# A change to a kernel

A Trainium2 kernel in Tile. Each change is traced through the code before it is run; then its result is given, and at the end why.

## The inputs

From the reference program:

~~~python
kernel_name = 'mk_hybrid_d1_jaxref_r4_fc7ed8'
~~~

The reference program's inputs, by name, type and shape:

~~~text
L0_attn_a_query: float32 [2, 1024, 512]
L0_attn_a_Wq: float32 [512, 512]
L0_attn_a_Wk: float32 [512, 512]
L0_attn_a_Wv: float32 [512, 512]
L0_attn_a_Wout: float32 [512, 512]
L0_attn_a_lambda_q1: float32 [16]
L0_attn_a_lambda_k1: float32 [16]
L0_attn_a_lambda_q2: float32 [16]
L0_attn_a_lambda_k2: float32 [16]
L0_attn_a_rms_weight: float32 [32]
L0_attn_b_ln_w: float32 [512]
L0_attn_b_ln_b: float32 [512]
L0_attn_b_W_in: float32 [512, 1536]
L0_attn_b_b_in: float32 [1536]
L0_attn_b_W_out: float32 [512, 512]
L0_attn_b_b_out: float32 [512]
L0_ffn_router_w: float32 [8, 512]
L0_ffn_down_w: float32 [8, 16, 512]
L0_ffn_up_w: float32 [8, 512, 16]
~~~

## The kernel

This version passes the check below. Parts that the changes do not touch are left out, as marked.

~~~python
import math
from contextlib import ExitStack
from inspect import isgeneratorfunction
import numpy as np
import concourse.bass as bass
import concourse.tile as tile
from concourse import mybir
from concourse.masks import make_identity
from concourse._compat import with_exitstack
F32 = mybir.dt.float32
AF = mybir.ActivationFunctionType
ALU = mybir.AluOpType
AX = mybir.AxisListType
PSUM = bass.MemoryType.PSUM
P = 128
NB, T, E = 2, 1024, 512
NT = NB * T
JT = T // P
NTILE = NT // P
EC = E // P
NH, HD = 16, 16
NQ = 4
NE, NI = 8, 16
LAMBDA_INIT = 0.8 - 0.6 * math.exp(-0.3 * 12)
EPS = 1e-5
NEG = -1e30
def constants():
    f = np.float32
    t = np.arange(T, dtype=f)
    def tiled(a):
        return np.ascontiguousarray(a.reshape(JT, P, -1).transpose(1, 0, 2).reshape(P, -1))
# ... lines 32 to 42 left out
    tri = np.tile(np.tril(np.ones((NE, NE), f), -1).reshape(1, -1), (P, 1))
    return {"c_rope_a": rope_a, "c_rope_b": rope_b, "c_filt": filt_k, "c_tri": tri}
@with_exitstack
def hybrid_layer_kernel(ctx: ExitStack, tc: tile.TileContext, i: dict, out: bass.AP):
# ... lines 47 to 49 left out
    const = ctx.enter_context(tc.tile_pool(name="const", bufs=1))
    stat = ctx.enter_context(tc.tile_pool(name="stat", bufs=4))
    x_dram = i["query"].rearrange("b (j p) e -> p (b j) e", p=P)
    out_v = out.rearrange("b (j p) e -> p (b j) e", p=P)
    ident = const.tile([P, P], F32, tag="ident", name="ident")
    make_identity(nc, ident)
    def rsqrt(v, n, key):
        return rsqrt_step(v, rsqrt_tables(v, n, key), n, key)
    def rsqrt_tables(v, n, key):
        r0 = stat.tile([P, n], F32, tag=f"r0_{n}", name=f"r0_{key}")
        nc.scalar.activation(r0, v, AF.Ln)
        nc.scalar.activation(r0, r0, AF.Exp, scale=-0.5)
        return r0
    def rsqrt_step(v, r0, n, key):
        t = stat.tile([P, n], F32, tag=f"rt_{n}", name=f"rt_{key}")
        nc.vector.scalar_tensor_tensor(t, v, -0.5, r0, ALU.mult, ALU.mult)
        nc.vector.tensor_mul(t, t, r0)
        r = stat.tile([P, n], F32, tag=f"rr_{n}", name=f"rr_{key}")
        nc.vector.scalar_tensor_tensor(r, t, 1.5, r0, ALU.add, ALU.mult)
        return r
    def norm_stats(srcs, key):
        n = len(srcs)
        mv = stat.tile([P, n, 2], F32, tag=f"mv_{n}", name=f"mv_{key}")
        for k, s in enumerate(srcs):
            st = stat.tile([P, 6], F32, tag="bnst", name=f"bn_{key}_{k}")
            nc.vector.bn_stats(st, s)
            nc.vector.bn_aggr(mv[:, k, :], st)
        v = stat.tile([P, n], F32, tag=f"var_{n}", name=f"var_{key}")
        nc.vector.tensor_scalar_add(v, mv[:, :, 1], EPS)
        return mv, rsqrt(v, n, key)
    def normalize(dst, src, mv, rstd, k):
        nc.vector.tensor_scalar(
            dst, src, mv[:, k, 0:1], rstd[:, k : k + 1], ALU.subtract, ALU.mult
        )
    PLACE = [2, 7, 6, 5, 4, 3, 1, 0]
    late = ctx.enter_context(ExitStack())
    with ExitStack() as sa:
        keep = sa.enter_context(tc.tile_pool(name="keep", bufs=1))
        a_sb = [keep.tile([P, JT, E], F32, tag=f"a{b}", name=f"a_{b}") for b in range(NB)]
        wrms = keep.tile([P, 1], F32, tag="wrms", name="wrms")
        neg_lam = keep.tile([P, 1], F32, tag="neg_lam", name="neg_lam")
        with ExitStack() as sp:
            early = ExitStack()
            wa = early.enter_context(tc.tile_pool(name="wa", bufs=1, side="right"))
            proj = early.enter_context(tc.tile_pool(name="proj", bufs=2, side="right"))
            big = sp.enter_context(tc.tile_pool(name="big", bufs=1))
            tally = sp.enter_context(tc.tile_pool(name="tally", bufs=2))
            work = sp.enter_context(tc.tile_pool(name="work", bufs=2))
            ps_s = sp.enter_context(tc.tile_pool(name="ps_s", bufs=3, space=PSUM))
            ps_m = sp.enter_context(tc.tile_pool(name="ps_m", bufs=2, space=PSUM))
            def misc(name):
                return ps_m.tile([P, 512], F32, tag="misc", name=name)
            def spare(name):
                return ps_s.tile([P, 2, 512], F32, tag="s", name=name)[:, 0, :]
            xin = {}
            def load_x(n):
                xin[n] = proj.tile([P, E], F32, tag="xin", name=f"xin_{n}", bufs=4)
                nc.sync.dma_start(xin[n], x_dram[:, n, :])
            for n in range(4):
                load_x(n)
            rope_a = wa.tile([P, 3, JT, HD // 2], F32, tag="rope_a", name="rope_a_sb")
            nc.sync.dma_start(rope_a, i["c_rope_a"].rearrange("p (s j f) -> p s j f", s=3, j=JT))
            wqkv = wa.tile([P, EC, NQ, 384], F32, tag="wqkv", name="wqkv")
# ... lines 113 to 123 left out
            lam_in = wa.tile([P, 4, HD], F32, tag="lam_in", name="lam_in")
            for k, name in enumerate(("lambda_q1", "lambda_q2", "lambda_k1", "lambda_k2")):
                nc.sync.dma_start(lam_in[:, k, :], i[name].partition_broadcast(P))
            wdr = const.tile([P, EC, P + NE], F32, tag="wdr", name="wdr_sb")
            nc.sync.dma_start(wdr, i["w_dr"].rearrange("(c p) f -> p c f", p=P))
            wup = const.tile([P, E], F32, tag="wup", name="wup_sb")
            nc.sync.dma_start(wup, i["w_up"])
            tri = const.tile([P, NE, NE], F32, tag="tri", name="tri_sb")
            nc.sync.dma_start(tri, i["c_tri"].rearrange("p (e f) -> p e f", e=NE))
            mask = big.tile([P, T], F32, tag="mask", name="mask")
            nc.gpsimd.memset(mask, 0.0)
            nc.gpsimd.affine_select(
                out=mask[:, T - P : T],
                in_=mask[:, T - P : T],
# ... lines 138 to 144 left out
            for k in range(2):
                qp = wa.tile([P, 16, 32], F32, tag=f"qkpad{k}", name=f"qkpad{k}")
                nc.gpsimd.memset(qp, 0.0)
                qkpads.append(qp)
            vals = [big.tile([P, JT, P], F32, tag=f"v{k}", name=f"v{k}") for k in range(3)]
            lp = wa.tile([P, 2, HD], F32, tag="lp", name="lp")
            nc.vector.tensor_mul(lp, lam_in[:, 0:2, :], lam_in[:, 2:4, :])
            ls = wa.tile([P, 2], F32, tag="ls", name="ls")
# ... lines 153 to 158 left out
            xnT = {}
            def norm(b, g):
                xs = [xin[b * JT + 2 * g + k] for k in range(2)]
                mv, rstd = norm_stats(xs, f"a{b}_{g}")
                for k in range(2):
                    normalize(xs[k], xs[k], mv, rstd, k)
            def spread(b, j, bank):
                if j == 0:
                    xnT[b] = wa.tile([P, EC, T], F32, tag="xnT", name=f"xnT_{b}")
                xt = xin[b * JT + j]
                tp = bank(f"xnTp_{b}_{j}")
                for c in range(EC):
                    nc.tensor.transpose(tp[:, c * P : (c + 1) * P], xt[:, c * P : (c + 1) * P], ident)
                yield
                nc.scalar.copy(xnT[b][:, :, j * P : (j + 1) * P], tp.rearrange("p (c q) -> p c q", c=EC))
            qkT = {}
            COS, SIN, NSIN = range(3)
            def project(b, qt, j, bank, lo=0, hi=384):
# ... lines 177 to 191 left out
                raw = proj.tile([P, 16, HD // 2, 2], F32, tag="raw", name=f"raw_{key}")
# ... lines 193 to 196 left out
                rb = proj.tile([P, 16, HD // 2, 2], F32, tag="rb", name=f"rb_{key}")
# ... lines 198 to 205 left out
            def turn(b, qt, j, bank):
                if j == 0:
                    qkT[b, qt] = big.tile([P, 2, 2, T], F32, tag="qkT", name=f"qkT_{b}_{qt}", bufs=2)
                tp = bank(f"qkTp_{b}_{qt}_{j}")
                qp = qkpads[j % 2]
                for c in range(4):
                    nc.tensor.transpose(
                        tp[:, c * P : (c + 1) * P],
                        qp[:, 4 * c : 4 * c + 4, :].rearrange("p g f -> p (g f)"),
                        ident,
                    )
                yield
                nc.scalar.copy(
                    qkT[b, qt][:, :, :, j * P : (j + 1) * P], tp.rearrange("p (s k q) -> p s k q", s=2, k=2)
                )
            def entry(h, j):
                return 2 * PLACE[j] + h
            PHASES = []
# ... lines 224 to 227 left out
            NP = len(PHASES)
            units = [(b, qt, blk) for b in range(NB) for qt in range(NQ) for blk in range(2)]
            NU = len(units)
# ... lines 231 to 233 left out
            SYNC = mybir.DependencyInfo(mybir.DependencyClass.Sync, mybir.DependencyReason.DATA)
            def scores(n, ph):
# ... lines 236 to 238 left out
                if ph == 0:
                    least[n] = tally.tile([P, 16, 2], F32, tag="least", name=f"least_{n}")
                    sums[n] = [
                        tally.tile([P, 16], F32, tag=f"sums{mm}", name=f"sums{mm}_{n}") for mm in range(2)
                    ]
                key = f"{n}_{ph}"
                s = [ps_s.tile([P, T], F32, tag="s", name=f"s{mm}_{key}") for mm in range(2)]
                ps = [
                    work.tile([P, T], F32, tag=f"p{mm}", name=f"p{mm}_{key}", bufs=(4, 2)[mm])
# ... lines 248 to 250 left out
                for h, j in rows:
                    w = P * (j + 1)
                    spans.append((at, w, entry(h, j)))
                    for s0 in range(0, w, 512):
                        pieces.append((s0, h, j, at + s0, min(512, w - s0)))
                    at += w
                assert at == T
                second, relay = [], None
                first = sorted(p for p in pieces if not p[0])
                for mm, (s0, h, j, c0, w) in [(mm, p) for mm in range(2) for p in first] + [
                    (mm, p) for p in pieces if p[0] for mm in range(2)
                ]:
                    if s0 and len(rows) > 1 and relay is None:
                        relay = nc.sync.nop()
                        for ins in second:
                            tc.add_manual_dep(relay.ins, ins, SYNC, reason="one bank, two heads")
                    r0 = 64 * h + 32 * mm
                    ins = nc.tensor.matmul(
                        s[mm][:, c0 : c0 + w],
                        t[r0 : r0 + HD, 0, blk, j * P : (j + 1) * P],
                        t[r0 : r0 + HD, 1, blk, s0 : s0 + w],
                        start=True,
                        stop=True,
                    )
                    if relay is not None:
                        tc.add_manual_dep(ins.ins, relay.ins.name, SYNC, reason="one bank, two heads")
                    elif c0 >= 512:
                        second.append(ins.ins.name)
                held[n, ph] = s, ps, spans
            def exponentials(n, ph, mm):
                s, ps, spans = held[n, ph]
                for c0, w, e in spans:
                    low = least[n][:, e, mm : mm + 1]
                    sv = s[mm][:, c0 : c0 + w]
                    nc.vector.tensor_tensor_reduce(
                        sv, sv, mask[:, T - w : T], -(HD**-0.5), 3.0e38, ALU.add, ALU.min, low
                    )
                for c0, w, e in spans:
                    low = least[n][:, e, mm : mm + 1]
                    sv = s[mm][:, c0 : c0 + w]
                    nc.scalar.activation(
                        ps[mm][:, c0 : c0 + w],
                        sv,
                        AF.Exp,
                        bias=low,
                        scale=-1.0,
                        accum_out=sums[n][mm][:, e : e + 1],
                    )
            def join(n, ph):
# ... lines 300 to 304 left out
                ratio = tally.tile([P, 2], F32, tag="ratio", name=f"ratio_{key}", bufs=4)
# ... lines 306 to 308 left out
                for k, (c0, w, _) in enumerate(spans):
# ... lines 310 to 316 left out
                    )
                weights[n, ph] = ps[0]
            def transpose(n, ph, half):
                if half == 0:
                    dt = work.tile([P, JT, P], F32, tag="dt", name=f"dt_{n}_{ph}", bufs=7)
                    k = 0
                    for h, j in PHASES[ph]:
                        for kk in range(j + 1):
                            turned[n, h, j, kk] = (dt, k)
                            k += 1
                    weights[n, ph] = (weights[n, ph], dt)
                d, dt = weights[n, ph]
                tp = misc(f"dtp_{n}_{ph}_{half}")
                for k in range(4):
                    c0 = 512 * half + k * P
                    nc.tensor.transpose(tp[:, k * P : (k + 1) * P], d[:, c0 : c0 + P], ident)
                yield
                nc.scalar.copy(dt[:, 4 * half : 4 * half + 4, :], tp.rearrange("p (k q) -> p k q", k=4))
            PARTS = [
# ... lines 336 to 347 left out
            def weigh(n, part):
# ... lines 349 to 366 left out
                oT = work.tile([P, 3 * P], F32, tag="oT", name=f"oT_{n}_{part}")
                nc.scalar.copy(oT[:, 0:full], po[:, 0:full])
                nc.scalar.copy(oT[64:P, full : full + P], po[64:P, full : full + P])
                turned[n, part] = oT
            def finish(n, part):
                oT = turned[n, part]
                tp = misc(f"oTp_{n}_{part}")
                full = P * (part + 1)
                for c0 in range(0, full, P):
                    nc.tensor.transpose(tp[:, c0 : c0 + P], oT[:, c0 : c0 + P], ident)
                nc.tensor.transpose(tp[:, full : full + 64], oT[64:P, full : full + P], ident[64:P, 64:P])
                turned[n, part] = tp
                yield
            def place(n, part):
                b, qt, blk = units[n]
                tp = turned[n, part]
                lo, hi, _ = PARTS[part]
                rec = tally.tile([P, 5, 2], F32, tag="rec", name=f"rec_{n}_{part}")[:, 0 : hi - lo, :]
                nc.vector.reciprocal(rec, sums[n][0][:, 2 * lo : 2 * hi].rearrange("p (r h) -> p r h", h=2))
                col = 32 * (4 * qt + 2 * blk)
                nc.vector.tensor_mul(
                    a_sb[b][:, lo:hi, col : col + 64].rearrange("p r (h f) -> p r h f", h=2),
                    tp[:, 0 : 64 * (hi - lo)].rearrange("p (r h f) -> p r h f", h=2, f=32),
                    rec[:, :, :, None].to_broadcast([P, hi - lo, 2, 32]),
                )
            small, large, front = {}, {}, {}
            def at(which, t, what, *args):
                which.setdefault(t, []).append((what, args))
            def do(which, t):
                for what, args in which.pop(t, ()):
                    finished(what(*args))
            def finished(piece):
                for _ in piece or ():
                    pass
            for n in range(NU):
                t = n * NP
                nxt = n // 2 + 1
                if nxt < NB * NQ:
                    b, qt = divmod(nxt, NQ)
                    for k, (t_in, t_turn, t_v) in enumerate(((0, 3, 3), (1, 4, 6), (4, 6, 6), (5, 8, 8))):
                        j = 4 * (n % 2) + k
                        if qt == 0:
                            if j % 2 == 0:
                                for q in range(2):
                                    at(large, t + t_in - 8 + q, load_x, b * JT + j + q)
                                at(large, t + t_in - 4, norm, b, j // 2)
                            at(small, t + t_in - 1, spread, b, j, misc)
                        at(large, t + t_in, project, b, qt, j, misc, 0, 256)
                        at(large, t + t_v, project, b, qt, j, misc, 256, 384)
                        at(small, t + t_turn, turn, b, qt, j, misc)
                for h, (t_sum, t_end) in enumerate(((7, 8), (NP + 2, NP + 3))):
                    at(large, t + t_sum, weigh, n, h)
                    at(small, t + t_end, finish, n, h)
                    at(large, t + t_end, place, n, h)
            mix = {}
            def mix_filter(k, half):
                if half == 0:
                    mix["y", k] = mixt.tile([P, E], F32, tag="y", name=f"y_{k}", bufs=2)
                y = misc(f"yp_{k}_{half}")[:, 0:256]
                cols = slice(256 * half, 256 * half + 256)
                for kk in range(JT):
                    nc.tensor.matmul(
                        y,
                        filt[:, (k - kk) % JT, :],
                        a_sb[0][:, PLACE[kk], cols],
                        start=(kk == 0),
                        stop=(kk == JT - 1),
                    )
                mix["yp", k, half] = y
                yield
            def mix_copy(k, half):
                nc.scalar.copy(mix["y", k][:, 256 * half : 256 * half + 256], mix.pop(("yp", k, half)))
                if half == 1:
                    sq = mix["sq", k] = mixt.tile([P, E], F32, tag="sq", name=f"ysq_{k}", bufs=1)
                    nc.gpsimd.tensor_mul(sq, mix["y", k], mix["y", k])
            def mix_sum(k):
                ms = mix["ms", k] = stat.tile([P, NH], F32, tag="ms", name=f"yms_{k}")
                nc.vector.tensor_reduce(
                    ms, mix.pop(("sq", k)).rearrange("p (h f) -> p h f", h=NH), AX.X, ALU.add
                )
                nc.vector.tensor_scalar(ms, ms, 1.0 / (2 * HD), EPS, ALU.mult, ALU.add)
            def mix_tables(k):
                mix["r0", k] = rsqrt_tables(mix["ms", k], NH, f"y{k}")
            def mix_scale(k):
                r = rsqrt_step(mix.pop(("ms", k)), mix.pop(("r0", k)), NH, f"y{k}")
                yn = mix["yn", k] = mixt.tile([P, E], F32, tag="yn", name=f"yn_a{k}", bufs=1)
                nc.gpsimd.tensor_mul(
                    yn.rearrange("p (h f) -> p h f", h=NH),
                    mix.pop(("y", k)).rearrange("p (h f) -> p h f", h=NH),
                    r[:, :, None].to_broadcast([P, NH, 2 * HD]),
                )
            def mix_turn(k):
                tp = misc(f"ytp_{k}")
                yn = mix.pop(("yn", k))
                for c in range(EC):
                    nc.tensor.transpose(tp[:, c * P : (c + 1) * P], yn[:, c * P : (c + 1) * P], ident)
                yield
                yT = mix["yT", k] = mixt.tile([P, EC, P], F32, tag="yT", name=f"yT_a{k}", bufs=1)
                nc.scalar.copy(yT, tp.rearrange("p (c q) -> p c q", c=EC))
            def mix_project(k, half):
                z = misc(f"zp_{k}_{half}")[:, 0:256]
                for c in range(EC):
                    nc.tensor.matmul(
                        z,
                        mix["yT", k][:, c, :],
                        wout[:, c, 256 * half : 256 * half + 256],
                        start=(c == 0),
                        stop=(c == EC - 1),
                    )
                mix["z", k, half] = z
                yield
            def mix_add(k, half):
                xv = x_sb[:, k, 256 * half : 256 * half + 256]
                nc.vector.tensor_add(xv, xv, mix.pop(("z", k, half)))
            for k in range(JT):
                t = (NU - 2) * NP + 2 + 2 * k
                for half in range(2):
                    at(large, t + half, mix_filter, k, half)
                    at(front, t + half + 1, mix_copy, k, half)
                    at(large, t + 4 + half, mix_project, k, half)
                    at(front, t + 5 + half, mix_add, k, half)
                at(large, t + 2, mix_sum, k)
# ... lines 489 to 492 left out
            with tc.manual_schedule(engines=ordered):
# ... lines 494 to 497 left out
                for j in range(JT + 1):
                    if j < JT:
                        finished(project(0, 0, j, spare))
                    if j >= 1:
                        finished(turn(0, 0, j - 1, spare))
                for t in range(NU * NP + 5):
                    now, last, old = (divmod(t - k, NP) if 0 <= t - k < NU * NP else None for k in range(3))
                    do(front, t)
                    lead = small.pop(t, [])
                    rest = large.pop(t, [])
                    turns = [transpose(*old, half) for half in range(2)] if old else []
                    begun = []
                    def begin(what, args):
                        piece = what(*args)
                        if piece is not None:
                            next(piece)
                            begun.append(piece)
# ... lines 515 to 528 left out
                    for what, args in lead:
                        piece = what(*args)
                        if piece is not None:
                            next(piece)
                            smalls.append(piece)
                    if now:
                        exponentials(*now, 0)
                    for piece in turns + smalls:
                        finished(piece)
                    if now:
                        exponentials(*now, 1)
                    if last:
                        join(*last)
                    for piece in begun:
                        finished(piece)
                    for what, args in rest:
                        finished(what(*args))
                    if t == (NU - 2) * NP:
                        early.close()
                        xpool = late.enter_context(
                            tc.tile_pool(name="xpool", bufs=1, side="right", reuse_waits="tile")
                        )
                        x_sb = xpool.tile([P, NTILE, E], F32, tag="x", name="x_sb")
                        mixw = sa.enter_context(
                            tc.tile_pool(name="mixw", bufs=1, side="right", reuse_waits="tile")
                        )
                        filt = mixw.tile([P, JT, P], F32, tag="filt", name="filt_sb")
                        nc.sync.dma_start(filt, i["c_filt"].rearrange("p (d q) -> p d q", d=JT))
                        wout = mixw.tile([P, EC, E], F32, tag="wout", name="wout_sb")
                        nc.sync.dma_start(wout, i["Wout"].rearrange("(c p) f -> p c f", p=P))
                        for g in range(4):
                            nc.sync.dma_start(x_sb[:, 4 * g : 4 * g + 4, :], x_dram[:, 4 * g : 4 * g + 4, :])
                        for c in range(EC):
                            nc.gpsimd.tensor_scalar_mul(wout[:, c, :], wout[:, c, :], wrms)
                        mixt = sp.enter_context(
                            tc.tile_pool(name="mixt", bufs=1, side="right", reuse_waits="tile")
                        )
                assert not small and not large and not front
        with ExitStack() as sb:
            wb = sb.enter_context(tc.tile_pool(name="wb", bufs=1, reuse_waits="tile"))
            work = sb.enter_context(tc.tile_pool(name="workb", bufs=2, reuse_waits="tile"))
            ps_w = sb.enter_context(tc.tile_pool(name="ps_w", bufs=6, space=PSUM))
            ps_t = sb.enter_context(tc.tile_pool(name="ps_t", bufs=2, space=PSUM))
            def load_b(name, src, shape):
                t = wb.tile(shape, F32, tag=name, name=f"{name}_sb")
                nc.sync.dma_start(t, src)
                return t
            win = wb.tile([P, EC, 3 * E], F32, tag="win", name="win_sb")
# ... lines 577 to 584 left out
            bias = wb.tile([P, 3 * E], F32, tag="bias", name="bias_sb")
            nc.sync.dma_start(bias, i["b_in"].partition_broadcast(P))
            bout = wb.tile([P, E], F32, tag="bout", name="bout_sb")
            nc.sync.dma_start(bout, i["b_out"].partition_broadcast(P))
            one = wb.tile([P, 1], F32, tag="one", name="one")
            nc.gpsimd.memset(one, 1.0)
            def wide(name):
                return ps_w.tile([P, 512], F32, tag="wide", name=name)
            def w2k(name, tag, bufs=2):
                return work.tile([P, E], F32, tag=tag, name=name, bufs=bufs)
            def transposes(src, key):
                tp = ps_t.tile([P, 512], F32, tag="tp", name=f"tp_{key}")
                for c in range(EC):
                    nc.tensor.transpose(tp[:, c * P : (c + 1) * P], src[:, c * P : (c + 1) * P], ident)
                return tp.rearrange("p (c q) -> p c q", c=EC)
            def transposed(dst, src, key):
                nc.scalar.copy(dst, transposes(src, key))
            def moments(n, key):
                st = stat.tile([P, 6], F32, tag="bnst", name=f"bn_{key}")
                nc.vector.bn_stats(st, x_sb[:, n, :])
                mv = stat.tile([P, 2], F32, tag="mv", name=f"mv_{key}")
                nc.vector.bn_aggr(mv, st)
                return mv
            ys, yns, yTs = {}, {}, {}
            def filtered(n):
                b, j = divmod(n, JT)
                y = wide(f"y_{n}")
                for k in range(JT):
                    nc.tensor.matmul(
                        y, filt[:, (j - k) % JT, :], a_sb[b][:, PLACE[k], :], start=(k == 0), stop=(k == JT - 1)
                    )
                sq = w2k(f"sq_{n}", "sq", bufs=1)
                nc.scalar.activation(sq, y, AF.Square)
                ms = stat.tile([P, NH], F32, tag="ms", name=f"ms_{n}")
                nc.vector.tensor_reduce(ms, sq.rearrange("p (h f) -> p h f", h=NH), AX.X, ALU.add)
                nc.vector.tensor_scalar(ms, ms, 1.0 / (2 * HD), EPS, ALU.mult, ALU.add)
                r = rsqrt(ms, NH, f"m{n}")
                yns[n] = w2k(f"yn_{n}", "yn", bufs=1)
                nc.vector.tensor_mul(
                    yns[n].rearrange("p (h f) -> p h f", h=NH),
                    y.rearrange("p (h f) -> p h f", h=NH),
                    r[:, :, None].to_broadcast([P, NH, 2 * HD]),
                )
            def mixed(n):
                yT = work.tile([P, EC, P], F32, tag="yT", name=f"yT_{n}", bufs=1)
                transposed(yT, yns[n], f"y{n}")
                yTs[n] = yT
            def projected(n):
                z = wide(f"z_{n}")
                for c in range(EC):
                    nc.tensor.matmul(z, yTs[n][:, c, :], wout[:, c, :], start=(c == 0), stop=(c == EC - 1))
                nc.vector.tensor_add(x_sb[:, n, :], x_sb[:, n, :], z)
            scales, xns, xTs, hidden, acts = {}, {}, {}, {}, {}
            def expert_norm(ns, which):
                key = f"f{which}_{ns[0]}"
                g = len(ns)
                mv = stat.tile([P, g, 2], F32, tag=f"mv_{g}", name=f"mv_{key}")
                for k, n in enumerate(ns):
                    st = stat.tile([P, 6], F32, tag="bnst", name=f"bn_{key}_{k}")
                    nc.vector.bn_stats(st, x_sb[:, n, :])
                    nc.vector.bn_aggr(mv[:, k, :], st)
                v = stat.tile([P, g], F32, tag=f"var_{g}", name=f"var_{key}")
                nc.vector.tensor_scalar_add(v, mv[:, :, 1], EPS)
                r = rsqrt(v, g, key)
                if g == 1:
                    xns[n] = w2k(f"xn_{key}", "xn")
                    nc.vector.tensor_scalar(xns[n], x_sb[:, n, :], mv[:, 0, 0:1], r, ALU.subtract, ALU.mult)
                    return
                shift = stat.tile([P, g], F32, tag=f"shift_{g}", name=f"shift_{key}")
                nc.vector.scalar_tensor_tensor(shift, mv[:, :, 0], -1.0, r, ALU.mult, ALU.mult)
                for k, n in enumerate(ns):
                    scales[n] = r[:, k : k + 1], shift[:, k : k + 1]
            def expert_scale(n):
                if n in scales:
                    r, shift = scales.pop(n)
                    xns[n] = w2k(f"xn_g{n}", "xn")
                    nc.scalar.activation(xns[n], x_sb[:, n, :], AF.Identity, bias=shift, scale=r)
            def expert_turn(ns, which):
                for n in ns[:2]:
                    expert_scale(n)
                for k, n in enumerate(ns):
                    key = f"f{which}_{n}"
                    xTs[n] = work.tile([P, EC, P], F32, tag="fxT", name=f"xT_{key}", bufs=4)
                    turned = transposes(xns.pop(n), key)
                    if k + 2 < len(ns):
                        expert_scale(ns[k + 2])
                    nc.scalar.copy(xTs[n], turned)
            def expert_hidden(ns, which):
                key = f"f{which}_{ns[0]}"
                hidden[key] = banks = []
                for k0 in range(0, len(ns), 2):
                    part = ns[k0 : k0 + 2]
                    hr = wide(f"hr_{key}_{k0}")[:, 0 : len(part) * (P + NE)]
                    hr = hr.rearrange("p (k f) -> p k f", k=len(part))
                    for k, n in enumerate(part):
                        xT = xTs.pop(n)
                        for c in range(EC):
                            nc.tensor.matmul(
                                hr[:, k, :], xT[:, c, :], wdr[:, c, :], start=(c == 0), stop=(c == EC - 1)
                            )
                    banks.append((slice(k0, k0 + len(part)), hr[:, :, 0:P], hr[:, :, P : P + NE]))
            def expert_gate(ns, which):
# ... lines 687 to 689 left out
                sg = work.tile([P, 4, P], F32, tag="sg", name=f"sg_{key}")[:, 0:g, :]
                mx = stat.tile([P, g], F32, tag=f"mx_{g}", name=f"mx_{key}")
                w = stat.tile([P, g, NE], F32, tag=f"gw_{g}", name=f"gw_{key}")
# ... lines 693 to 702 left out
                sm = stat.tile([P, g], F32, tag=f"sm_{g}", name=f"sm_{key}")
# ... lines 704 to 708 left out
                both = work.tile([P, 2, 4, NE, NE], F32, tag="xn", name=f"ranks_{key}")
# ... lines 710 to 714 left out
                rank = stat.tile([P, g, NE], F32, tag=f"rank_{g}", name=f"rank_{key}")
                nc.vector.tensor_reduce(rank, gt, AX.X, ALU.add)
                gate = stat.tile([P, g, NE], F32, tag=f"gate_{g}", name=f"gate_{key}")
# ... lines 718 to 723 left out
            def expert_back(ns, which):
                key = f"f{which}_{ns[0]}"
                g = len(ns)
                sg = acts.pop(key)
                tp = ps_t.tile([P, 4, P], F32, tag="tp", name=f"atp_{key}")[:, 0:g, :]
                for k in range(g):
                    nc.tensor.transpose(tp[:, k, :], sg[:, k, :], ident)
                aT = work.tile([P, 4, P], F32, tag="aT", name=f"aT_{key}", bufs=1)[:, 0:g, :]
                nc.scalar.copy(aT, tp)
                acts[key] = aT
            def expert_up(ns, which):
                key = f"f{which}_{ns[0]}"
                aT = acts.pop(key)
                for k, n in enumerate(ns):
                    po = wide(f"po_{key}_{k}")
                    nc.tensor.matmul(po, aT[:, k, :], wup, start=True, stop=True)
                    nc.vector.tensor_add(x_sb[:, n, :], x_sb[:, n, :], po)
                    if which == 1:
                        nc.sync.dma_start(out_v[:, n, :], x_sb[:, n, :])
            def prepare():
                lnb_w = work.tile([P, EC, P], F32, tag="hT", name="lnb_w", bufs=1)
                nc.vector.tensor_copy(lnb_w, lnb[:, :, None].to_broadcast([P, EC, P]))
                for s in range(3):
                    pb = wide(f"pbias_{s}")
                    for c in range(EC):
                        nc.tensor.matmul(
                            pb, lnb_w[:, c, :], win[:, c, s * E : (s + 1) * E], start=(c == 0), stop=(c == EC - 1)
                        )
                    nc.vector.tensor_add(bias[:, s * E : (s + 1) * E], bias[:, s * E : (s + 1) * E], pb)
                for c in range(EC):
                    nc.gpsimd.tensor_scalar_mul(win[:, c, :], win[:, c, :], lnw[:, c : c + 1])
            hns, hTs, qkvs, QTs, acc, wss = {}, {}, {}, {}, {}, {}
            def attn_norm(n):
                key = f"b{n}"
                mv = moments(n, key)
                v = stat.tile([P, 2], F32, tag="var_b", name=f"var_{key}")
                nc.vector.tensor_scalar_add(v[:, 0:1], mv[:, 1:2], EPS)
                nc.vector.tensor_scalar(v[:, 1:2], mv[:, 1:2], 1.0 + EPS, EPS * EPS, ALU.mult, ALU.add)
                r = rsqrt(v, 2, key)
                hn = w2k(f"hn_{key}", "hn", bufs=1)
                nc.vector.tensor_scalar(hn, x_sb[:, n, :], mv[:, 0:1], r[:, 1:2], ALU.subtract, ALU.mult)
                hns[n] = hn
                xb = w2k(f"xb_{key}", "xn")
                nc.gpsimd.tensor_scalar(xb, x_sb[:, n, :], mv[:, 0:1], r[:, 0:1], ALU.subtract, ALU.mult)
                nc.gpsimd.tensor_add(xb, xb, bout)
                nc.gpsimd.tensor_add(x_sb[:, n, :], x_sb[:, n, :], xb)
            def attn_turn(n):
                hTs[n] = work.tile([P, EC, P], F32, tag="hT", name=f"hT_b{n}", bufs=1)
                transposed(hTs[n], hns.pop(n), f"b{n}")
            def rope(t, j, key):
                left = t[:, 0 : E // 2].rearrange("p (f s) -> p f s", s=2)
                cos = rope_b[:, 0, j, :, None].to_broadcast([P, E // 4, 2])
                sin = rope_b[:, 1, j, :]
                ra = work.tile([P, E // 4, 2], F32, tag="ra", name=f"ra_{key}")
                rb = work.tile([P, E // 4, 2], F32, tag="rb", name=f"rb_{key}")
                nc.vector.tensor_mul(ra, left, cos)
                nc.vector.scalar_tensor_tensor(rb[:, :, 0], left[:, :, 1], -1.0, sin, ALU.mult, ALU.mult)
                nc.gpsimd.tensor_mul(rb[:, :, 1], left[:, :, 0], sin)
                nc.gpsimd.tensor_add(left, ra, rb)
            def attn_qkv(n, s):
                b, j = divmod(n, JT)
                key = f"{'qkv'[s]}{n}"
                if s == 2:
                    n2 = stat.tile([P, 1], F32, tag="n2", name=f"n2_{n}")
# ... lines 788 to 799 left out
                if s == 2:
                    nc.gpsimd.tensor_mul(t, t, qkvs[n, 1])
                    if j == 0:
                        acc[b] = work.tile([P, E], F32, tag="acc", name=f"acc_{b}", bufs=1)
# ... lines 804 to 806 left out
            def attn_q(n):
                QTs[n] = work.tile([P, EC, P], F32, tag="QT", name=f"QT_{n}", bufs=9)
                transposed(QTs[n], qkvs[n, 0], f"q{n}")
            def attn_sum(b):
                pc = wide(f"pc_{b}")
                for c in range(EC):
                    nc.tensor.matmul(pc[:, c : c + 1], acc[b][:, c * P : (c + 1) * P], one, start=True, stop=True)
                col = stat.tile([P, EC], F32, tag="acol", name=f"acol_{b}")
                nc.vector.tensor_copy(col, pc[:, 0:EC])
                wss[b] = work.tile([P, EC, E], F32, tag="ws", name=f"ws_{b}", bufs=1)
                for c in range(EC):
                    nc.vector.tensor_scalar_mul(wss[b][:, c, :], wob[:, c, :], col[:, c : c + 1])
            def attn_out(n):
                py = wide(f"py_{n}")
                for c in range(EC):
                    nc.tensor.matmul(py, QTs[n][:, c, :], wss[n // JT][:, c, :], start=(c == 0), stop=(c == EC - 1))
                nc.vector.tensor_add(x_sb[:, n, :], x_sb[:, n, :], py)
            with tc.manual_schedule(engines=ordered):
                group = [[4 * g + k for k in range(4)] for g in range(2)]
                pair = [[n, n + 1] for n in range(8, 16, 2)]
                for t in range(NTILE + 2):
                    def due(what, n, *args, listed=False):
                        if 0 <= n < NTILE:
                            what([n] if listed else n, *args)
                    mixing = t < JT
                    if mixing:
                        due(expert_back, t - 1, 0, listed=True)
                    due(expert_norm, t, 0, listed=True)
                    if mixing:
                        if t == 0:
                            expert_turn([0], 0)
                            expert_hidden([0], 0)
                        filtered(JT + t)
                    if 1 <= t <= JT:
                        mixed(JT + t - 1)
                    if mixing:
                        due(expert_up, t - 1, 0, listed=True)
                        due(attn_norm, t - 1)
                    due(attn_qkv, t - 2, 1)
                    if not mixing:
                        due(expert_back, t - 1, 0, listed=True)
                    if t:
                        due(expert_turn, t, 0, listed=True)
                    if t == 0:
                        prepare()
                    if t == 14:
                        expert_turn(group[0], 1)
                    due(attn_qkv, t - 2, 0)
                    if not mixing:
                        due(expert_up, t - 1, 0, listed=True)
                        due(attn_norm, t - 1)
# ... lines 858 to 877 left out
                    if 1 <= t <= JT:
                        projected(JT + t - 1)
                    due(attn_q, t - 2)
                    if t in (13, 16):
                        expert_norm(group[t // 16], 1)
                expert_hidden(group[1], 1)
                attn_sum(1)
# ... lines 885 to 918 left out
def kernel(**inputs):
# ... lines 920 to 934 left out
    args = {
        k[3:]: nc.dram_tensor(k, a.shape, mybir.dt.from_np(a.dtype), kind="ExternalInput").ap()
        for k, a in arrays.items()
    }
    out = nc.dram_tensor("out_dram", (NB, T, E), F32, kind="ExternalOutput").ap()
# ... lines 940 to 944 left out
~~~

## The check

Each version is built for the chip and then run in the instruction-level simulator with its race detector on. The run must end, and the outputs must be finite and agree with the reference within bounds. A version can fail by a data race, a semaphore race, a deadlock, NaN or inf, wrong values, a read of memory that it has not written, or a refusal by the build. The simulator fills memory that was never written with NaN and refuses most reads of bytes that still belong to an earlier tile. Tile gives a tile its slot at its first write; tiles of one tag take their slots in the order in which the code first writes them, while other ready work may be reordered; a deadlock over slots is found when the kernel is built.

## Change 1, to the kernel above

~~~diff
--- before.py
+++ after.py
@@ -87,6 +87,7 @@
         keep = sa.enter_context(tc.tile_pool(name="keep", bufs=1))
         a_sb = [keep.tile([P, JT, E], F32, tag=f"a{b}", name=f"a_{b}") for b in range(NB)]
         wrms = keep.tile([P, 1], F32, tag="wrms", name="wrms")
+        filt = keep.tile([P, JT, P], F32, tag="filt", name="filt_sb")
         neg_lam = keep.tile([P, 1], F32, tag="neg_lam", name="neg_lam")
         with ExitStack() as sp:
             early = ExitStack()
@@ -130,6 +131,7 @@
             nc.sync.dma_start(wup, i["w_up"])
             tri = const.tile([P, NE, NE], F32, tag="tri", name="tri_sb")
             nc.sync.dma_start(tri, i["c_tri"].rearrange("p (e f) -> p e f", e=NE))
+            nc.sync.dma_start(filt, i["c_filt"].rearrange("p (d q) -> p d q", d=JT))
             mask = big.tile([P, T], F32, tag="mask", name="mask")
             nc.gpsimd.memset(mask, 0.0)
             nc.gpsimd.affine_select(
@@ -162,6 +164,22 @@
                 mv, rstd = norm_stats(xs, f"a{b}_{g}")
                 for k in range(2):
                     normalize(xs[k], xs[k], mv, rstd, k)
+            norms = {}
+            def norm_sums(n):
+                st = stat.tile([P, 6], F32, tag="bnst", name=f"bn_x{n}")
+                nc.vector.bn_stats(st, xin[n])
+                mv = stat.tile([P, 2], F32, tag="mv", name=f"mv_x{n}")
+                nc.vector.bn_aggr(mv, st)
+                v = stat.tile([P, 1], F32, tag="var_1", name=f"var_x{n}")
+                nc.vector.tensor_scalar_add(v, mv[:, 1:2], EPS)
+                norms[n] = mv, v
+            def norm_tables(n):
+                mv, v = norms[n]
+                norms[n] = mv, v, rsqrt_tables(v, 1, f"x{n}")
+            def norm_scale(n):
+                mv, v, r0 = norms.pop(n)
+                r = rsqrt_step(v, r0, 1, f"x{n}")
+                nc.gpsimd.tensor_scalar(xin[n], xin[n], mv[:, 0:1], r, ALU.subtract, ALU.mult)
             def spread(b, j, bank):
                 if j == 0:
                     xnT[b] = wa.tile([P, EC, T], F32, tag="xnT", name=f"xnT_{b}")
@@ -256,26 +274,24 @@
                     at += w
                 assert at == T
                 second, relay = [], None
-                first = sorted(p for p in pieces if not p[0])
-                for mm, (s0, h, j, c0, w) in [(mm, p) for mm in range(2) for p in first] + [
-                    (mm, p) for p in pieces if p[0] for mm in range(2)
-                ]:
+                for s0, h, j, c0, w in sorted(pieces, key=lambda p: (p[0], -p[3])):
                     if s0 and len(rows) > 1 and relay is None:
                         relay = nc.sync.nop()
                         for ins in second:
                             tc.add_manual_dep(relay.ins, ins, SYNC, reason="one bank, two heads")
-                    r0 = 64 * h + 32 * mm
-                    ins = nc.tensor.matmul(
-                        s[mm][:, c0 : c0 + w],
-                        t[r0 : r0 + HD, 0, blk, j * P : (j + 1) * P],
-                        t[r0 : r0 + HD, 1, blk, s0 : s0 + w],
-                        start=True,
-                        stop=True,
-                    )
-                    if relay is not None:
-                        tc.add_manual_dep(ins.ins, relay.ins.name, SYNC, reason="one bank, two heads")
-                    elif c0 >= 512:
-                        second.append(ins.ins.name)
+                    for mm in range(2):
+                        r0 = 64 * h + 32 * mm
+                        ins = nc.tensor.matmul(
+                            s[mm][:, c0 : c0 + w],
+                            t[r0 : r0 + HD, 0, blk, j * P : (j + 1) * P],
+                            t[r0 : r0 + HD, 1, blk, s0 : s0 + w],
+                            start=True,
+                            stop=True,
+                        )
+                        if relay is not None:
+                            tc.add_manual_dep(ins.ins, relay.ins.name, SYNC, reason="one bank, two heads")
+                        elif c0 >= 512:
+                            second.append(ins.ins.name)
                 held[n, ph] = s, ps, spans
             def exponentials(n, ph, mm):
                 s, ps, spans = held[n, ph]
@@ -318,7 +334,7 @@
                 weights[n, ph] = ps[0]
             def transpose(n, ph, half):
                 if half == 0:
-                    dt = work.tile([P, JT, P], F32, tag="dt", name=f"dt_{n}_{ph}", bufs=7)
+                    dt = work.tile([P, JT, P], F32, tag="dt", name=f"dt_{n}_{ph}", bufs=6)
                     k = 0
                     for h, j in PHASES[ph]:
                         for kk in range(j + 1):
@@ -389,7 +405,7 @@
                     tp[:, 0 : 64 * (hi - lo)].rearrange("p (r h f) -> p r h f", h=2, f=32),
                     rec[:, :, :, None].to_broadcast([P, hi - lo, 2, 32]),
                 )
-            small, large, front = {}, {}, {}
+            small, middle, large, front = {}, {}, {}, {}
             def at(which, t, what, *args):
                 which.setdefault(t, []).append((what, args))
             def do(which, t):
@@ -403,21 +419,24 @@
                 nxt = n // 2 + 1
                 if nxt < NB * NQ:
                     b, qt = divmod(nxt, NQ)
-                    for k, (t_in, t_turn, t_v) in enumerate(((0, 3, 3), (1, 4, 6), (4, 6, 6), (5, 8, 8))):
+                    for k, (t_x, t_in, t_turn, t_v) in enumerate(
+                        ((-2, 0, 3, 3), (0, 1, 6, 6), (2, 4, 7, 6), (4, 5, 8, 8))
+                    ):
                         j = 4 * (n % 2) + k
                         if qt == 0:
-                            if j % 2 == 0:
-                                for q in range(2):
-                                    at(large, t + t_in - 8 + q, load_x, b * JT + j + q)
-                                at(large, t + t_in - 4, norm, b, j // 2)
-                            at(small, t + t_in - 1, spread, b, j, misc)
+                            at(large, t + t_in - 9, load_x, b * JT + j)
+                            at(large, t + t_in - 6, norm_sums, b * JT + j)
+                            at(small, t + t_in - 5, norm_tables, b * JT + j)
+                            at(large, t + t_in - 5, norm_scale, b * JT + j)
+                            at(small, t + t_x, spread, b, j, misc)
                         at(large, t + t_in, project, b, qt, j, misc, 0, 256)
                         at(large, t + t_v, project, b, qt, j, misc, 256, 384)
                         at(small, t + t_turn, turn, b, qt, j, misc)
-                for h, (t_sum, t_end) in enumerate(((7, 8), (NP + 2, NP + 3))):
-                    at(large, t + t_sum, weigh, n, h)
-                    at(small, t + t_end, finish, n, h)
-                    at(large, t + t_end, place, n, h)
+                ends = ((7, 8), (NP + 2, NP + 5)) if n < NU - 1 else ((7, 8), (NP + 2, NP + 3))
+                for part, (t_sum, t_end) in enumerate(ends):
+                    at(large, t + t_sum, weigh, n, part)
+                    at(small, t + t_end, finish, n, part)
+                    at(middle, t + t_end, place, n, part)
             mix = {}
             def mix_filter(k, half):
                 if half == 0:
@@ -531,10 +550,13 @@
                         if piece is not None:
                             next(piece)
                             smalls.append(piece)
+                    for piece in smalls:
+                        finished(piece)
                     if now:
                         exponentials(*now, 0)
-                    for piece in turns + smalls:
+                    for piece in turns:
                         finished(piece)
+                    do(middle, t)
                     if now:
                         exponentials(*now, 1)
                     if last:
@@ -552,8 +574,6 @@
                         mixw = sa.enter_context(
                             tc.tile_pool(name="mixw", bufs=1, side="right", reuse_waits="tile")
                         )
-                        filt = mixw.tile([P, JT, P], F32, tag="filt", name="filt_sb")
-                        nc.sync.dma_start(filt, i["c_filt"].rearrange("p (d q) -> p d q", d=JT))
                         wout = mixw.tile([P, EC, E], F32, tag="wout", name="wout_sb")
                         nc.sync.dma_start(wout, i["Wout"].rearrange("(c p) f -> p c f", p=P))
                         for g in range(4):
@@ -563,7 +583,7 @@
                         mixt = sp.enter_context(
                             tc.tile_pool(name="mixt", bufs=1, side="right", reuse_waits="tile")
                         )
-                assert not small and not large and not front
+                assert not small and not large and not middle and not front
         with ExitStack() as sb:
             wb = sb.enter_context(tc.tile_pool(name="wb", bufs=1, reuse_waits="tile"))
             work = sb.enter_context(tc.tile_pool(name="workb", bufs=2, reuse_waits="tile"))
@@ -750,8 +770,10 @@
                             pb, lnb_w[:, c, :], win[:, c, s * E : (s + 1) * E], start=(c == 0), stop=(c == EC - 1)
                         )
                     nc.vector.tensor_add(bias[:, s * E : (s + 1) * E], bias[:, s * E : (s + 1) * E], pb)
-                for c in range(EC):
-                    nc.gpsimd.tensor_scalar_mul(win[:, c, :], win[:, c, :], lnw[:, c : c + 1])
+                for s in (1, 0, 2):
+                    for c in range(EC):
+                        part = win[:, c, s * E : (s + 1) * E]
+                        nc.gpsimd.tensor_scalar_mul(part, part, lnw[:, c : c + 1])
             hns, hTs, qkvs, QTs, acc, wss = {}, {}, {}, {}, {}, {}
             def attn_norm(n):
                 key = f"b{n}"
@@ -831,9 +853,8 @@
                     mixing = t < JT
                     if mixing:
                         due(expert_back, t - 1, 0, listed=True)
-                    due(expert_norm, t, 0, listed=True)
-                    if mixing:
                         if t == 0:
+                            expert_norm([0], 0)
                             expert_turn([0], 0)
                             expert_hidden([0], 0)
                         filtered(JT + t)
@@ -842,13 +863,13 @@
                     if mixing:
                         due(expert_up, t - 1, 0, listed=True)
                         due(attn_norm, t - 1)
+                    if t == 1:
+                        prepare()
                     due(attn_qkv, t - 2, 1)
                     if not mixing:
                         due(expert_back, t - 1, 0, listed=True)
                     if t:
                         due(expert_turn, t, 0, listed=True)
-                    if t == 0:
-                        prepare()
                     if t == 14:
                         expert_turn(group[0], 1)
                     due(attn_qkv, t - 2, 0)
@@ -878,6 +899,7 @@
                     if 1 <= t <= JT:
                         projected(JT + t - 1)
                     due(attn_q, t - 2)
+                    due(expert_norm, t + 1, 0, listed=True)
                     if t in (13, 16):
                         expert_norm(group[t // 16], 1)
                 expert_hidden(group[1], 1)
~~~

### Trace

1. Hunks in order.
 - `filt` moves to `keep` (8x128 fp32, 4 KiB a partition); its load is issued early on the sync queue and the load in `mixw` goes.
 - New `norm_sums`, `norm_tables` and `norm_scale` use stat tags `bnst`, `mv`, `var_1`, `r0_1`, `rt_1`, `rr_1`, and write `xin` on GpSimd.
 - `scores` re-sorts its pieces and alternates `mm` inside.
 - Tag `dt` goes from 7 slots to 6.
 - A fourth table, `middle`, takes `place`.
 - Schedule times of `load_x`, the norms, `spread`, `turn` and `finish` change; tags `xin`, `xnT`, `misc` and the tiles `qkpads` are touched.
 - In the step loop `smalls` finish before `exponentials(*now, 0)`, and `turns` after it.
 - `prepare` scales `win` in s-slices and moves to t == 1; `expert_norm` runs one step ahead.

2. `filt`. The load precedes every reader, and `keep` outlives both `mix_filter` and `filtered`. No key changes. A space total cannot be formed from the printed lines.

3. New norms. `norm_sums` at t_in-6 writes `norms[n]` in `large`; `norm_tables` at t_in-5 in `small` reads it one step later; `norm_scale` at t_in-5 in `large` follows the small list. Each name exists before its read. `nc.gpsimd.tensor_scalar` has only SBUF operands, which suits an engine that, per the Trainium skill's PSUM page, cannot reach PSUM. `xin` has 4 slots: the load of tile 12 (t+0) needs tile 8 spread at t-2, 13 (t+1) needs 9 at t+0, 14 (t+4) needs 10 at t+2, and 15 (t+5) needs 11 at t+4. These fit.

4. `scores`. `sorted(pieces, key=lambda p: (p[0], -p[3]))` puts all s0 == 0 pieces first, and the relay still appears before the first s0 == 512 piece, once `second` holds the earlier pieces with c0 >= 512. Each `mm` has its own `s` tile, hence its own banks. The set of edges is kept. Which rows share a phase is left out.

5. `dt` with 6 slots. `weigh` and `PARTS` are left out, so the number of live `dt` tiles cannot be counted. Open, and not used.

6. Number of phases. `assert at == T` makes each phase 1024 wide. Two heads times (1+...+8) x 128 is 9216, so NP is 9.

7. `finish` and `place` at NP+5 = 14. `sums[n]` has 2 slots and `sums[n+2]` begins at t+18, after t+14. `oT_n_1`, written at t+11, is read at t+14, before the `weigh` at t+16. For n = NU-1 the end is NU*9+3, inside `range(NU * NP + 5)`. No fault here.

8. `qkpads`. `turn` reads `qp = qkpads[j % 2]`. The new rows are (t_in, t_turn) = (0,3), (1,6), (4,7), (5,8). For k=0, pad 0 is filled at t and turned at t+3, before k=2 refills it at t+4. For k=1, pad 1 is filled at t+1 and turned at t+6, but k=3 has the same parity and its `project(..., 0, 256)` runs at t+5.
 Could the pad be filled by the 256..384 call instead? For k=0 that call sits in `large` at t+3, and the pad is turned in `small` at t+3, whose lead generators emit their transposes before any left-over `large` work; the q and k columns are the first 256 in any case. So the 0..256 call is the writer, though its writing line is left out. Hence `turn` of j=1 transposes the q and k of j=3, and j=5 those of j=7. Tile orders the accesses, so this is not a race: the values are finite and belong to the wrong tokens. That is a value fault, visible if the run gets so far.

9. `xnT`. It comes from `wa`, bufs=1, tag `xnT`, and `spread` allocates `xnT_1` at j == 0. Batch 1, qt 0 has nxt = 4, so n = 6 and t = 54. With t_x = -2, `spread(1, 0)` is in `small` at step 52; before the change it was at 54-1 = 53.
 The last user of `xnT_0` is batch 0, qt 3: n = 5, t = 45, k = 3, t_v = 8, that is `project(0, 3, 7, misc, 256, 384)` at step 53. The body that reads `xnT` is partly left out, but `project` is the consumer for which `xnT` is built, and v cannot be formed without the normalised input.
 So at step 52 `nc.scalar.copy(xnT[b][:, :, ...], ...)` is the first write of `xnT_1` and must wait for the one slot, which is released only after a TensorE matmul of step 53.

10. Can TensorE reach that matmul? The `misc` tag has 2 slots. The transposes of `spread(1,0)` hold one of them until the blocked ScalarE copy reads it. `turns` of step 52 has two halves, each with its own `misc` tile, and each is drained by `nc.scalar.copy(dt...)`.
 In the new order `for piece in smalls: finished(piece)` comes before `exponentials(*now, 0)` and before the `turns` loop, so both `dt` copies sit behind the blocked copy on ScalarE. If the spread tile is taken first, half 0 takes the other bank and half 1 waits for a copy that cannot run. If the unseen lines start both halves first, they hold both banks and the spread transposes wait for copies queued behind the spread's own copy. Either way the `misc` tile of the project at step 53, later in the tag's order, is not reached.

11. A second path gives the same result. `ps_s` has 3 slots, and `scores` takes two a step. Scores of step 53 need a slot freed by the exponentials of step 52, which also stand behind the blocked copy on ScalarE. Before the change the spread was in step 53: its copy followed `exponentials(*now, 0)` and the `turns` copies, so TensorE could get to the project of that same step.
 The cycle is: ScalarE copy of 52 -> release of `xnT_0` -> TensorE project of 53 -> `misc` or `s` slot -> ScalarE work queued after the copy of 52. It rests on ScalarE and TensorE being kept in code order; `tc.manual_schedule(engines=ordered)` says so for some engines, and the list is left out. The Trainium skill's PSUM page gives ScalarE's queue as strict FIFO.

12. Remaining places. `prepare` at t == 1 still precedes the first `attn_qkv` at t == 2, and its three slices cover all of `win`. `expert_norm(t+1)` reads x rows whose `projected` add comes earlier (row 8 is added at t = 1 and normalised at t = 7). Its `xn` tile is consumed at the next `expert_turn`, and the other slot serves `xb` and the ranks. These close.

13. Weighing. Two faults were found. The slot cycle over `xnT` (steps 9 to 11) would stop the build's scheduling; the `qkpads` overwrite (step 8) would show only in the compared values. The cycle is met first if ScalarE is among the ordered engines, which the hand-placed order of copies and exponentials suggests. The forecast is a deadlock, with wrong values as the alternative.

Verdict before the run: it deadlocks (chance of passing: 3 in 100).

### Result

The version deadlocked.

~~~text
DeadlockException: Deadlock detected!
Tile xnT_1_3335 (needed by I-3342, InstTensorCopy from kernel.py::191) is waiting for a slot of tag 'xnT' of pool 'wa' (bufs=1); all of that tag's slots are held by xnT_0_183.
Tile xin_13_3568 (needed by I-3569, InstDMACopy from kernel.py::108) is waiting for a slot of tag 'xin' of pool 'proj' (bufs=4); all of that tag's slots are held by xin_10_3182, xin_11_3249, xin_12_3525, xin_9_2981.
Tile s1_5_8_3399 (needed by I-3403, InstMatmult from kernel.py::284) is waiting for a slot of tag 's' of pool 'ps_s' (bufs=3); all of that tag's slots are held by s0_5_7_3306, s0_5_8_3398, s1_5_7_3307.
If the tiles on a line above must be live at the same time, raise bufs= for their tag or give some of them another tag.
  line 962, in kernel: with tile.TileContext(nc) as tc:
~~~

## Trying a fix

Trace steps 9 to 11 found it: `spread(1, 0)` at step 52 needs the slot that `xnT_0` keeps until the project of step 53, and `s1_5_8` waits behind it. The `xin_13` line is a consequence. Step 8 found the second slip, in the `qkpads` times, mended here too.

~~~diff
--- before.py
+++ after.py
@@ -421,5 +421,5 @@
                     b, qt = divmod(nxt, NQ)
                     for k, (t_x, t_in, t_turn, t_v) in enumerate(
-                        ((-2, 0, 3, 3), (0, 1, 6, 6), (2, 4, 7, 6), (4, 5, 8, 8))
+                        ((-1, 0, 3, 3), (0, 1, 4, 6), (2, 4, 7, 6), (4, 5, 8, 8))
                     ):
                         j = 4 * (n % 2) + k
~~~

The spread moves to step 53, the step of the last reader of `xnT_0`. Turning j = 1 at t+4 precedes the refill of its pad at t+5. The main risk is left-out order: whether that project is started through `begin` or only in `rest`. Step 53 also carries a turn and a finish on two `misc` slots; `place` should free one. Later phases have not yet run. Passing is still more likely. Chance of passing: 77 in 100.

The patched version passed the check.

The run confirms the two changed times together, and with them the six `dt` slots; the patched version was not run on a chip. The patch cures the slot cycle. Where the project of step 53 starts was left open by the left-out lines, and the parity of the pad's writer was a guess at them. It gives up the spread's earlier step and the later turn of k = 1. Moving the last `t_v` from 8 to 6 would put the last reader at step 51, before a spread at step 52; that was not run, and whether `vals` and the `misc` slots allow it depends on left-out lines.

## Why change 1 failed

The rule that decides the case is the builder's: a tag's slot is taken at the new tile's first write, and with one slot that write waits for the old tile's last reader. Before the change spread and reader shared step 53, and the spread's copy stood behind that step's first exponentials. The patched version passes with the copy ahead of them, so moving the spread back to the reader's step was enough.

The second slip has another rule: a pad has to be turned before it is refilled. Tile orders accesses as the code writes them, so a late turn reads the values of the pad's next fill without a race. Before the change the turn at t+4 preceded the refill at t+5.

On a chip. The build stops while the instructions are being ordered, so no program exists and nothing reaches a chip.

The trace in hindsight. Steps 9 and 11 decided it: reader at 53, spread at 52, and the `s` slots. Step 10 rested on left-out lines and is not borne out: both of its branches make `misc` the stop within step 52, but the message names no `misc` tile, and TensorE's work stands at I-3403 of step 53 over `s`. Only its conclusion, that the project of step 53 is not reached, holds. The ordering of ScalarE, left open in step 11, is consistent with the result.

Step 8's second fault (k=1 turned at t+6, k=3 filled at t+5) was not run alone. The patched version has it removed by turning k=1 at t+4. Step 5's doubt over `dt` is closed for this check: the patched version passes with 6 slots.

To carry over. When a hand-ordered schedule moves the first write of a tag's new tile earlier, or the last reader of its old tile later, compute from the table the step of the last reader of the tile whose slot is needed. With one slot that is the tile just before. Then check what the waiting write now precedes on its engine.
